# A change to a kernel

A Trainium2 kernel in raw Bass. Each change is traced through the code before it is run; then its result is given, and at the end why.

## The inputs

From the reference program:

~~~python
kernel_name = 'mk_seq_postln_d1_jaxref_r8_8279a6'
~~~

The reference program's inputs, by name, type and shape:

~~~text
L0_attn_hidden_states: float32 [8, 512, 256]
L0_attn_Wq: float32 [256, 256]
L0_attn_Wk: float32 [256, 256]
L0_attn_Wv: float32 [256, 256]
L0_attn_Wo: float32 [256, 256]
L0_attn_Wg1: float32 [8, 256]
L0_attn_Wg2: float32 [256, 8]
L0_attn_o_norm_weight: float32 [8]
L0_ffn_shared_w1: float32 [2, 256, 176]
L0_ffn_shared_b1: float32 [2, 176]
L0_ffn_shared_w2: float32 [2, 176, 256]
L0_ffn_shared_b2: float32 [2, 256]
L0_ffn_routed_w1: float32 [16, 256, 176]
L0_ffn_routed_b1: float32 [16, 176]
L0_ffn_routed_w2: float32 [16, 176, 256]
L0_ffn_routed_b2: float32 [16, 256]
L0_ffn_centroids: float32 [16, 256]
L0_ffn_bias: float32 [16]
~~~

## The kernel

This version passes the check below. Parts that the changes do not touch are left out, as marked.

~~~python
from contextlib import ExitStack
import concourse.bass as bass
from concourse import mybir
from concourse.alu_op_type import AluOpType as ALU
ACT = mybir.ActivationFunctionType
AX = mybir.AxisListType
F32 = mybir.dt.float32
F16 = mybir.dt.float16
BF16 = mybir.dt.bfloat16
I32 = mybir.dt.int32
P = 128
B, S, D = 8, 512, 256
H, HD = 32, 8
CHUNK, TOPK = 32, 4
NCH = S // CHUNK
NT = S // P
KT = D // P
CPT = P // CHUNK
HG = 4
NG = H // HG
SLOTS = 4
HW = 64
CR = SLOTS * HD
QW = D + D + D + HD
NE, NS, DF, KR = 16, 2, 176, 4
FS, FR = NS * DF, NE * DF
NSH = 3
CHUNKS = [(0, P), (P, P), (2 * P, FS - 2 * P)] + [(FS + P * i, P) for i in range(FR // P)]
NC = len(CHUNKS)
# ... lines 30 to 35 left out
OFF = 2.0 ** 15
ROOT = 0x5F3759DF
# ... lines 38 to 46 stand in the diff
G_ID, G_CQ, G_CK, G_W = 0, 128, 256, 384
ROW_G1, ROW_GT = 32, 64
def build(nc, xT_d, x_d, wa_d, wg2_d, wo_d, w1_d, w2_d, cent_d, b2_d, cf_d, ch_d, cg_d, one_d, out_d):
    with ExitStack() as ctx:
        def sb(name, shape, dt=F32):
            return ctx.enter_context(nc.sbuf_tensor(name, shape, dt))
        def sem(name):
            return ctx.enter_context(nc.semaphore(name))
        W1 = sb("W1", [P, 2, KT, FS + FR], F16)
        W2 = sb("W2", [P, 2, NC, D], F16)
        WA = sb("WA", [P, KT, QW])
        WO = sb("WO", [P, KT, D])
        CENT = sb("CENT", [P, 2, KT, NE], F16)
        ROWS = sb("ROWS", [P, FR], F16)
        B2 = ROWS[ROW_GT:ROW_GT + NE + NS, 0:2 * D].bitcast(F32)
        WG2 = ROWS[ROW_G1:ROW_G1 + HD, 0:2 * D].bitcast(F32)
        onehot = ROWS[0:2 * NE, :]
        CF = sb("CF", [P, C_W])
# ... lines 65 to 71 stand in the diff
        rot = UK[:, 4096:6144].rearrange("p (t c) -> p t c", t=NT)
        EQ = UQ[:, 0:4096].bitcast(F16).rearrange("p (t h w) -> p t h w", t=NT, h=H)
        PT = (UK[:, 0:HG * SW].rearrange("p (h w) -> p h w", h=HG),
              UQ[:, :].rearrange("p (h w) -> p h w", h=HG))
        ropeb = sb("ropeb", [P, 2 * D])
# ... lines 77 to 82 stand in the diff
        rep = sb("rep", [P, H, TOPW])
        cbias = sb("cbias", [P, NT, H, NCH], F16)
# ... lines 85 to 91 stand in the diff
        CM = sb("CM", [P, H, SW // CHUNK])
        cmf = CM[:, :, :].rearrange("p h c -> p (h c)")
# ... lines 94 to 96 left out
        vst = sb("vst", [P, NT, HG, 32])
# ... lines 98 to 102 left out
        x1n = sb("x1n", [P, NT, D])
# ... lines 104 to 113 left out
        GR = sb("GR", [P, S])
        gT = GR[ROW_GT:ROW_GT + NE + NS, :]
        g1T = GR[ROW_G1:ROW_G1 + HD, :]
# ... lines 117 to 119 left out
        PS = ctx.enter_context(nc.psum_tensor("PS", [P, 8, 512], F32))
        PSH = PS[:, :, :].bitcast(F16)
        BK_H, BK_G, BK_Y = 4, 5, 6
        BK_PV, BK_OT = 4, 5
# ... lines 124 to 134 left out
        ind = CH[:, H_IND:H_IND + 64].rearrange("p (t n) -> p t n", t=NT)
        identb = CG[:, G_ID:G_ID + P]
# ... lines 137 to 143 stand in the diff
        dve_w = sem("dve_w")
        s_xT = sem("s_xT")
        s_x = sem("s_x")
        s_out = sem("s_out")
# ... lines 148 to 155 left out
        dve_kb = sem("dve_kb")
# ... lines 157 to 162 left out
        pe_mx = sem("pe_mx")
        dve_cm = sem("dve_cm")
# ... lines 165 to 170 stand in the diff
        act_eg = sem("act_eg")
        pe_sc = sem("pe_sc")
        act_p = sem("act_p")
        pool_v = sem("pool_v")
# ... lines 175 to 177 left out
        dve_otok = sem("dve_otok")
# ... lines 179 to 182 left out
        dve_x1 = sem("dve_x1")
# ... lines 184 to 186 left out
        dve_x1T = sem("dve_x1T")
# ... lines 188 to 199 left out
        dve_out = sem("dve_out")
        def settled_wait(eng, which, count):
            if not isinstance(count, int):
# ... lines 203 to 217 stand in the diff
                             (WO[:, :, :], wo_d.rearrange("(k p) n -> p k n", p=P)),
                             (CENTF[:, :, :], cent_d.rearrange("(k p) n -> p k n", p=P))):
# ... lines 220 to 248 stand in the diff
        def _(pe):
            for credit in (pe_eq2, pe_km, pe_gate, pe_mx, pe_oT):
                pe.sem_inc(credit, 1)
# ... lines 252 to 260 stand in the diff
                for j in range(NT):
                    if j >= 2:
# ... lines 263 to 267 left out
                    for k in range(KT):
                        mm = pe.matmul(PS[:, 2 + j % 2, 0:D], xT[:, k, j * P:(j + 1) * P], WA[:, k, 2 * D:3 * D],
                                       start=(k == 0), stop=(k == KT - 1))
                    mm.then_inc(pe_proj, 1)
            def chunk_gates(b):
# ... lines 273 to 285 left out
                for j, bank in ((1, 3), (2, 0), (3, 1)):
                    for m in range(KT):
                        mm = pe.matmul(PS[:, bank, m * D:(m + 1) * D], qT[:, m, j * P:(j + 1) * P], KB[:, m, :],
                                       start=True, stop=True)
                    mm.then_inc(pe_gate, 1)
            def stack(E, bank, g, done):
                for j in range(NT):
                    for pr in range(2):
# ... lines 294 to 315 stand in the diff
                for k in range(KT):
                    for j in range(NT):
                        mm = pe.transpose(PS[:, 4 + k, j * P:(j + 1) * P], x1n[:, j, k * P:(k + 1) * P], ident)
                    mm.then_inc(pe_x1T, 1)
# ... lines 320 to 343 left out
            def up(m, c, part):
                f0, w = hidden_cols(c)
                if part == 0:
                    pe.wait_ge(act_h, m * NC + c + 1)
                for n in (2 * part, 2 * part + 1):
                    k, (a, e) = n // 3, ((0, 0), (0, 1), (1, 0))[n % 3]
                    mm = pe.matmul(PS[0:w, BK_H, :], W1[:, a, k, bass.ds(f0, w)], x1T[:, e, k, :],
                                   start=(n == 0), stop=(n == 5))
                if part == 2 and isinstance(c, int) and c < NSH:
                    mm.then_inc(pe_h, 1)
            def gate_of(m, c):
                pe.wait_ge(dve_h, m * (NC - NSH) + c - NSH + 1)
                pe.matmul(PS[:, BK_G, :], onehot[:, bass.ds((c - NSH) * P, P)], gTp, start=True, stop=True).then_inc(pe_h, 1)
            def down(m, c, j):
                w = CHUNKS[c][1] if isinstance(c, int) else P
                if j == 0:
                    pe.wait_ge(pool_hp, m * NC + c + 2)
                cc = c if isinstance(c, int) else c
                for a, e in ((0, 0), (0, 1), (1, 0)):
                    last = isinstance(c, int) and c == NC - 1 and (a, e) == (1, 0)
                    slot = c % 2 if isinstance(c, int) else None
                    mm = pe.matmul(PS[:, BK_Y + j // 2, (j % 2) * D:(j % 2 + 1) * D],
                                   hp[0:w, slot, a, j * P:(j + 1) * P],
                                   W2[0:w, e, cc, :], start=False, stop=last, skip_group_check=True)
                if j == NT - 1:
                    mm.then_inc(pe_y, 1)
            def chunk_run(m, first, last, lag):
                for c in range(first, last):
                    for part in range(3):
                        up(m, c, part)
                    if c >= NSH:
                        gate_of(m, c)
                    if c > 0:
                        for j in range(NT):
                            down(m, c - 1, j)
            def turn(b, m):
                if m is not None:
                    x1_transpose(m)
# ... lines 382 to 387 stand in the diff
                        up(m, 0, part)
# ... lines 389 to 395 stand in the diff
                        n = b * NG + i * 2 + u
                        if m is not None:
                            c = Routed(i * 2 + C_TOPK[0] + u, u + C_TOPK[0])
# ... lines 399 to 406 left out
                        stack(EK, 2, i * 2 + u, pe_ek)
                        pe.wait_ge(act_eq, n + 1)
                        stack(EQ, 3, i * 2 + u, pe_eq)
# ... lines 410 to 460 stand in the diff
                        for hh in range(HG):
                            o, w = POFF[t], S - P * t
                            mm = pe.matmul(PS[32 * hh:32 * hh + 32, BK_PV, t * P:S], vst[:, t, hh, :], PT[u][:, hh, o:o + w],
                                           start=(t == 0), stop=(t == NT - 1), tile_position=(0, 32 * hh))
                    mm.then_inc(pe_pv, 1)
                def to_tokens(i, u):
                    n = b * NG + i * 2 + u
                    pe.wait_ge(dve_o, n + 1 + 1)
                    pe.wait_ge(dve_otok, n + 1)
                    for j in range(NT):
# ... lines 471 to 479 stand in the diff
                    outputs(i, 1)
                    to_tokens(i, 1)
                units(0, 0, RING)
# ... lines 483 to 501 stand in the diff
                    mm.then_inc(pe_aT, 1)
                pe.wait_ge(act_aT, (b + 1) * KT)
                for j in range(NT):
                    for k in range(KT):
                        mm = pe.matmul(PS[:, 2 + j // 2, (j % 2) * D:(j % 2 + 1) * D], aT[:, k, j * P:(j + 1) * P],
# ... lines 507 to 509 left out
            class Routed:
                def __init__(self, value, static):
                    self.value, self.slot = value, static % 2
                def before(self):
                    r = Routed(self.value - 1, 0)
                    r.slot = 1 - self.slot
                    return r
            def up_r(m, c, part):
                up(m, c.value, part)
            def down_r(m, c, j):
                if j == 0:
                    pe.wait_ge(pool_hp, m * NC + c.value + 2)
                for a, e in ((0, 0), (0, 1), (1, 0)):
                    mm = pe.matmul(PS[:, BK_Y + j // 2, (j % 2) * D:(j % 2 + 1) * D], hp[:, c.slot, a, j * P:(j + 1) * P],
                                   W2[:, e, bass.ds(c.value, 1), :].rearrange("p o n -> p (o n)"), start=False, stop=False,
                                   skip_group_check=True)
                if j == NT - 1:
                    mm.then_inc(pe_y, 1)
# ... lines 528 to 541 left out
        def _(act):
            for credit in (act_kz, act_eq, act_h):
                act.sem_inc(credit, 1)
            act.sem_inc(act_eq2, 2)
# ... lines 546 to 555 stand in the diff
            nc.scalar.activation(CENT[:, 0], CENTF[:, :, :], ACT.Copy).then_inc(act_w, 1)
            def relu(m, c, slot):
                w = CHUNKS[c][1] if isinstance(c, int) else P
                act.wait_ge(pe_h, m * NC + c + 1)
                act.wait_ge(pool_hp, m * NC + c + 1)
                bias = b1[0:w, c:c + 1] if isinstance(c, int) else b1[:, bass.ds(c, 1)]
                nc.scalar.activation(hr[0:w, :], PS[0:w, BK_H, :], ACT.Relu, bias=bias).then_inc(act_h, 1)
            def high(m, c, slot):
                w = CHUNKS[c][1] if isinstance(c, int) else P
                if isinstance(c, int) and c < NSH:
                    act.wait_ge(act_h, m * NC + c + 2)
                else:
                    act.wait_ge(dve_h, m * (NC - NSH) + c - NSH + 2)
                act.wait_ge(pe_y, m * NC + c + 1)
                nc.scalar.activation(hp[0:w, slot, 0, :], hr[0:w, :], ACT.Copy).then_inc(act_hp, 1)
            def chunks(m, first, last):
                for c in range(first, last):
                    relu(m, c, c % 2)
                    high(m, c, c % 2)
# ... lines 575 to 584 left out
            def gate_rows(m):
                act.wait_ge(pe_gT, m + 1)
                nc.scalar.activation(gTp, PSH[0:2 * NE, BK_Y + 1, 0:S], ACT.Copy).then_inc(act_gT, 1)
                nc.scalar.activation(gT, PS[ROW_GT:ROW_GT + NE + NS, BK_Y, :], ACT.Copy).then_inc(act_gT, 1)
            def turn(b, m):
                if m is not None:
                    x1T_parts(m)
# ... lines 592 to 598 stand in the diff
                    if j == 0:
                        act.wait_ge(pe_pv, b * NG + 2)
                    for E, c0, s0, step in ((EQ, 0, 0, 1), (EK, D, 0, 2)):
                        src = rot[:, j, c0:c0 + D].rearrange("p (h d) -> p h d", h=H).unsqueeze(2).to_broadcast([P, H, 2, HD])
                        dst = E[:, j, :, 0:CR].rearrange("p h (s d) -> p h s d", s=SLOTS)[:, :, s0:s0 + step + 1:step, :]
# ... lines 604 to 609 stand in the diff
                        act.wait_ge(dve_on, b)  if not isinstance(b, int) else None
                    nc.scalar.activation(qT[:, k, :], PS[:, k, :], ACT.Copy).then_inc(act_qT, 1)
                if m is not None:
# ... lines 613 to 626 stand in the diff
                                                 PSH[64 * h:64 * h + 64, 2, :].rearrange("p (a s) -> p a s", a=2),
                                                 ACT.Copy).then_inc(act_kz, 1)
# ... lines 629 to 672 stand in the diff
            turn(0, None)
            with act.Fori(1, B) as b:
# ... lines 675 to 682 left out
        def _(pool):
            for credit in (pool_v, pool_e, pool_hp):
                pool.sem_inc(credit, 1)
            nc.gpsimd.memset(kz[1][:, :, :], 0.0).then_inc(s_one, 1)
            nc.gpsimd.memset(hp[:, :, :, :], 0.0)
            nc.gpsimd.memset(vst[:, :, :, :], 0.0)
            pool.drain()
            nc.gpsimd.memset(vst[:, :, :, HD:HD + 1], 1.0).then_inc(s_init, 1)
            pool.wait_ge(dve_w, 4)
            nc.gpsimd.memset(kz[0][:, :, :], 0.0).then_inc(s_init, 1)
            def low(m, c, slot):
                w = CHUNKS[c][1] if isinstance(c, int) else P
                pool.wait_ge(act_hp, m * NC + c + 1)
                nc.gpsimd.tensor_tensor(hp[0:w, slot, 1, :], hr[0:w, :], hp[0:w, slot, 0, :],
                                        ALU.subtract).then_inc(pool_hp, 1)
            def turn(b, m):
                settled_wait(pool, pe_pv, b * NG + 2)
                nc.gpsimd.memset(EQ[:, :, :, CR:HW], 0.0)
                nc.gpsimd.memset(EK[:, :, :, CR + NCH:HW], 0.0)
                for j in range(NT):
                    nc.gpsimd.tensor_scalar(EK[:, j, :, CR:CR + NCH], ind[:, j:j + 1, :].to_broadcast([P, H, NCH]),
                                            1.0, 0.0, ALU.mult, ALU.add)
                    for n, (E, c0, hi, lo, step) in enumerate(((EQ, 0, 0, 2, 1), (EK, D, 0, 1, 2))):
                        pool.wait_ge(act_e, (b * NT + j) * 2 + n + 1)
                        src = rot[:, j, c0:c0 + D].rearrange("p (h d) -> p h d", h=H).unsqueeze(2).to_broadcast([P, H, 2, HD])
                        e4 = E[:, j, :, 0:CR].rearrange("p h (s d) -> p h s d", s=SLOTS)
                        ins = nc.gpsimd.tensor_tensor(e4[:, :, lo:lo + step + 1:step, :], src,
                                                      e4[:, :, hi:hi + step + 1:step, :], ALU.subtract)
                    ins.then_inc(pool_e, 1)
# ... lines 712 to 722 stand in the diff
                with pool.Fori(0, NG) as g:
                    settled_wait(pool, pe_pv, b * NG + g + 2)
# ... lines 725 to 733 stand in the diff
            for c in range(NC):
                low(B - 1, c, c % 2)
        @block.vector
        def _(dve):
# ... lines 738 to 743 stand in the diff
            nc.vector.memset(sc[:, :, NE:TOPW], PAD)
            nc.vector.tensor_tensor(rep[:, :, 0:NCH], gm_c[:, 0:1, :].to_broadcast([P, H, NCH]),
                                    sm_c[:, 0:1, :].to_broadcast([P, H, NCH]), ALU.max)
            dve.drain()
            nc.vector.tensor_scalar(cbias[:, 0], rep[:, :, 0:NCH], -OFF, None, ALU.max).then_inc(s_init, 1)
# ... lines 749 to 759 left out
            def link(ins):
                dve.drain()
                return ins
            def gated(m, c, slot):
                dve.wait_ge(pe_h, m * NC + c + 1)
                dve.wait_ge(act_h, m * NC + c + 2)
                nc.vector.tensor_tensor(hr[:, :], hr[:, :], PS[:, BK_G, :], ALU.mult).then_inc(dve_h, 1)
# ... lines 767 to 774 left out
            def layernorm(src, dst, done):
                for j in range(NT):
                    nc.vector.bn_stats(st6[:, j, :], src[:, j, :])
                dve.drain()
                for j in range(NT):
                    nc.vector.bn_aggr(mv[:, j, :], st6[:, j, :])
                dve.drain()
                link(nc.vector.tensor_scalar(ms[:, 0:NT], mv[:, :, 1], 1e-5, None, ALU.add))
                root(NT)
                for j in range(NT):
                    nc.vector.tensor_scalar(dst[:, j, :], src[:, j, :], mv[:, j, 0:1], ry[:, j:j + 1],
                                            ALU.subtract, ALU.mult).then_inc(done, 1)
# ... lines 787 to 811 left out
            def finish(m):
                dve.wait_ge(pe_y, (m + 1) * NC + 2)
                for i in range(2):
                    xs = x1n[:, 2 * i:2 * i + 2, :].rearrange("p t d -> p (t d)")
# ... lines 816 to 823 stand in the diff
                    x1T_parts(m)
                for j in range(NT):
                    dve.wait_ge(pe_proj, b * NT + j + 1)
                    if j == 0:
                        dve.wait_ge(pe_pv, b * NG + 2)
                        dve.wait_ge(pe_oT, b * NG + 1)
# ... lines 830 to 850 left out
                for j, bank in ((1, 3), (2, 0), (3, 1)):
                    dve.wait_ge(pe_gate, b * 3 + j + 1)
                    nc.vector.tensor_tensor(gmask[:, :, 0:NCH], PS[:, bank, :].rearrange("p (h n) -> p h n", n=NCH),
                                            gm_c[:, j:j + 1, :].to_broadcast([P, H, NCH]), ALU.add).then_inc(dve_gm, 1)
                    dve.drain()
# ... lines 856 to 866 stand in the diff
                    link(nc.vector.tensor_scalar(rep[:, :, 0:NCH], rep[:, :, 0:NCH], BIG, OFF, ALU.is_gt, ALU.mult))
# ... lines 868 to 892 stand in the diff
                    link(nc.vector.scalar_tensor_tensor(out=rep[:, :, 0:w], in0=cbias[:, j, :, 0:w], scalar=UNIT,
                                                        in1=CM[:, :, MOFF[j] // CHUNK:MOFF[j] // CHUNK + w],
                                                        op0=ALU.mult, op1=ALU.add))
                    link(nc.vector.tensor_reduce(negm[:, :], rep[:, :, 0:w], AX.X, ALU.max, negate=True))
                    link(nc.vector.tensor_scalar(negm[:, :], negm[:, :], 1.0 / UNIT, None, ALU.mult))
                    if j == 0:
                        dve.wait_ge(pe_eq, (b + 1) * NG)
# ... lines 900 to 907 stand in the diff
                    dve.wait_ge(pe_oT, n + 1)
# ... lines 909 to 918 left out
                link(nc.vector.scalar_tensor_tensor(out=ms[:, :], in0=rt[:, :], scalar=HD * 1e-6, in1=ms[:, :],
                                                    op0=ALU.mult, op1=ALU.add))
# ... lines 921 to 938 stand in the diff
                    nc.vector.tensor_tensor(x1n[:, 2 * i:2 * i + 2, :].rearrange("p t d -> p (t d)"), PS[:, 2 + i, :],
                                            x[:, 2 * i:2 * i + 2, :].rearrange("p t d -> p (t d)"), ALU.add).then_inc(dve_x1, 1)
                dve.drain()
# ... lines 942 to 1012 left out
~~~

## The check

Each version is built for the chip and then run in the instruction-level simulator with its race detector on. The run must end, and the outputs must be finite and agree with the reference within bounds. A version can fail by a data race, a semaphore race, a deadlock, NaN or inf, wrong values, a read of memory that it has not written, or a refusal by the build. The simulator fills memory that was never written with NaN and refuses most reads of bytes that still belong to an earlier tile. The race detector takes semaphore waits and drains, with what follows from them, as order. Queue order serves between TensorE's matmuls and transposes, except in the row-tile case below; on another engine it does not order a compute instruction's write after an earlier compute instruction's read, whatever the distance. It also counts as data races, when nothing orders them, two engines on one PSUM bank and 32-partition quadrant, reads included; two matmuls from different row tiles of one tiling mode into one bank and quadrant; and two Pool instructions in which different Q7 cores both read or both write the same 16 partitions, the cores being counted from each operand's start partition. A wait on an engine's compute instruction covers its earlier compute instructions. Most reads of SBUF or PSUM bytes last written under another tensor's name are refused, padding included.

## Change 1, to the kernel above

~~~diff
--- before.py
+++ after.py
@@ -38,9 +38,16 @@
 MOFF = {3: 0, 2: 512, 0: 896, 1: 1024}
 POFF = {0: 0, 1: 512, 3: 896, 2: 1024}
 SW = 1280
-NU = 20
-RING = 4
-C_FIRST, C_TOPK, C_MAX, C_BIAS, C_OUT = (0, 3), (3, 11), (11, 19), (19, 22), (22, 25)
+NU = 5
+TU = NG * NU
+RING = 2
+C_FIRST, C_TOPK, C_MAX, C_BIAS = (0, 3), (3, 11), (11, 23), (23, 25)
+MAX_STEPS = 2
+MU = TU // MAX_STEPS
+MC = (C_MAX[1] - C_MAX[0]) // MAX_STEPS
+DEALT = [(c, part) for c in range(MC) for part in range(8)]
+def dealt(u):
+    return DEALT[u * len(DEALT) // MU:(u + 1) * len(DEALT) // MU]
 C_ID, C_COS, C_SIN, C_AVG, C_BM, C_GM, C_SM, C_ONW, C_RB, C_B1 = 0, 128, 144, 160, 164, 180, 244, 308, 309, 325
 C_W = C_B1 + NC
 H_ID, H_IND, H_W = 0, 128, 192
@@ -65,7 +72,6 @@
         CH = sb("CH", [P, H_W], F16)
         CG = sb("CG", [P, G_W], BF16)
         xT = sb("xT", [P, KT, S])
-        x = xT[:, :, :].rearrange("p k s -> p (k s)").rearrange("p (t d) -> p t d", t=NT)
         UK = sb("UK", [P, 6144])
         UQ = sb("UQ", [P, HG * SW])
         EK = UK[:, 0:4096].bitcast(F16).rearrange("p (t h w) -> p t h w", t=NT, h=H)
@@ -77,6 +83,7 @@
         KB = ropeb[:, :].rearrange("p (k d) -> p k d", k=KT)
         osb = ropeb
         v = sb("v", [P, NT, D])
+        x = v
         qT = sb("qT", [P, KT, S])
         eg = qT[:, :, :].rearrange("p k s -> p (k s)").rearrange("p (t d) -> p t d", t=NT)
         gmask = sb("gmask", [P, H, TOPW])
@@ -85,7 +92,6 @@
         qET = sb("qET", [P, H // 2, S], F16)
         qf = qET[:, :, :].rearrange("p a s -> p (a s)").bitcast(F32)
         aT = qf[:, 0:1024].rearrange("p (k s) -> p k s", k=KT)
-        yout = qf[:, 1024:2048].rearrange("p (t d) -> p t d", t=NT)
         sq = qf[:, 2048:3072].rearrange("p (h d) -> p h d", d=HD)
         kz = (sb("kz0", [P, H // 2, S], F16),
               sb("kz1", [P, H // 2, S], F16))
@@ -137,7 +143,7 @@
         causal_q = CG[:, G_CQ:G_CQ + P]
         causal_k = CG[:, G_CK:G_CK + P]
         s_const = sem("s_const")
-        s_w = sem("s_w")
+        s_w = [sem(f"s_w{n}") for n in range(4)]
         s_init = sem("s_init")
         s_one = sem("s_one")
         act_w = sem("act_w")
@@ -165,6 +171,7 @@
         dve_bias = sem("dve_bias")
         pe_eq2 = sem("pe_eq2")
         act_eq2 = sem("act_eq2")
+        dve_eq2 = sem("dve_eq2")
         pe_g1 = sem("pe_g1")
         act_g1 = sem("act_g1")
         pe_g = sem("pe_g")
@@ -203,15 +210,12 @@
                 count = eng.to_reg(count)
                 eng.wait_ge(s_one, 1)
             eng.wait_ge(which, count)
-        def max_blocks(u):
-            return (((0, 3),), ((0, 2), (0, 0)), ((0, 1), (1, 1)), ((1, 3),), ((1, 2), (1, 0)))[u]
-        def prob_blocks(u):
-            return (((0, 0),), ((0, 1), (0, 3)), ((0, 2), (1, 2)), ((1, 0),), ((1, 1), (1, 3)))[u]
         block = ctx.enter_context(nc.Block())
         NCONST = 10
         @block.sync
         def _(sp):
             sp.sem_inc(s_out, 16)
+            sp.dma_start(xT[:, :, :], xT_d[0:1].rearrange("o (k p) s -> p (o k) s", p=P)).then_inc(s_xT, 16)
             for dst, src in ((CF[:, :], cf_d), (CH[:, :], ch_d), (CG[:, :], cg_d),
                              (WA[:, :, :], wa_d.rearrange("(k p) n -> p k n", p=P)),
                              (WG2, wg2_d), (B2, b2_d), (onehot, one_d),
@@ -220,29 +224,29 @@
                 sp.dma_start(dst, src).then_inc(s_const, 16)
             w1_v = w1_d.rearrange("(k p) n -> k p n", p=P)
             w2_v = w2_d.rearrange("(c p) n -> p c n", p=P)
-            sp.dma_start(UK[:, 0:FS + FR], w1_v[0]).then_inc(s_w, 16)
-            sp.wait_ge(s_w, 16)
-            sp.dma_start(UQ[:, 0:FS + FR], w1_v[1]).then_inc(s_w, 16)
-            sp.wait_ge(s_w, 32)
-            sp.dma_start(qf[:, 0:13 * D].rearrange("p (c n) -> p c n", n=D), w2_v[:, 0:13]).then_inc(s_w, 16)
-            sp.wait_ge(s_w, 48)
             k0f = kz[0][:, :, :].rearrange("p a s -> p (a s)").bitcast(F32)
-            sp.dma_start(k0f[:, 0:12 * D].rearrange("p (c n) -> p c n", n=D), w2_v[:, 13:NC]).then_inc(s_w, 16)
+            sp.dma_start(UK[:, 0:FS + FR], w1_v[0]).then_inc(s_w[0], 16)
+            sp.dma_start(UQ[:, 0:FS + FR], w1_v[1]).then_inc(s_w[1], 16)
+            sp.dma_start(qf[:, 0:13 * D].rearrange("p (c n) -> p c n", n=D), w2_v[:, 0:13]).then_inc(s_w[2], 16)
+            sp.dma_start(k0f[:, 0:12 * D].rearrange("p (c n) -> p c n", n=D), w2_v[:, 13:NC]).then_inc(s_w[3], 16)
             def load_xT(b):
-                settled_wait(sp, dve_x1, b * 2 + 1)
                 sp.dma_start(xT[:, :, :], xT_d[bass.ds(b, 1)].rearrange("o (k p) s -> p (o k) s", p=P)).then_inc(s_xT, 16)
             def load_x(b):
-                settled_wait(sp, pe_g1, b + 1)
-                sp.dma_start(x, x_d[bass.ds(b, 1)].rearrange("o (t p) d -> p (o t) d", p=P)).then_inc(s_x, 16)
+                settled_wait(sp, pool_v, (b + 1) * NG + 1)
+                sp.dma_start(x[:, :, :], x_d[bass.ds(b, 1)].rearrange("o (t p) d -> p (o t) d", p=P)).then_inc(s_x, 16)
             def store(b):
                 settled_wait(sp, dve_out, (b + 1) * NT)
-                sp.dma_start(out_d[bass.ds(b, 1)].rearrange("o (t p) d -> p (o t) d", p=P), yout).then_inc(s_out, 16)
-            load_xT(0)
+                sp.dma_start(out_d[bass.ds(b, 1)].rearrange("o (t p) d -> p (o t) d", p=P), x1n[:, :, :]).then_inc(s_out, 16)
+            sp.wait_ge(pe_g1, 1)
+            load_xT(1)
             load_x(0)
-            with sp.Fori(1, B) as b:
-                load_xT(b)
+            with sp.Fori(1, B - 1) as b:
+                settled_wait(sp, pe_g1, b + 1)
+                load_xT(b + 1)
+                store(b - 1)
                 load_x(b)
-                store(b - 1)
+            store(B - 2)
+            load_x(B - 1)
             store(B - 1)
             sp.wait_ge(s_out, 16 * B + 16)
         @block.tensor
@@ -252,9 +256,6 @@
             pe.sem_inc(pe_y, 2)
             pe.sem_inc(pe_pv, 2)
             pe.wait_ge(s_const, 16 * (NCONST - 1))
-            pe.wait_ge(s_init, 3)
-            pe.wait_ge(act_w, 5)
-            pe.wait_ge(dve_w, 6)
             def project(b):
                 pe.wait_ge(s_xT, 16 * b + 16)
                 pe.wait_ge(dve_x1, 2 * b + 1)
@@ -294,22 +295,22 @@
                         mm = pe.transpose(PSH[:, bank, pr * S + j * P:pr * S + (j + 1) * P],
                                           E[:, j, bass.ds(g * HG + 2 * pr, 2), :].rearrange("p h w -> p (h w)"), identh)
                 mm.then_inc(done, 1)
-            def score_unit(g8, u, by_key):
-                pair = g8 * 4 + u // 5
-                blocks = (prob_blocks if by_key else max_blocks)(u % 5)
-                for n, (hh, t) in enumerate(blocks):
+            def score_unit(g, r, d, by_key):
+                flat = PS[:, 2 * r:2 * r + 2, :].rearrange("p a c -> p (a c)")
+                off, wide = (POFF, (0, 1, 3)) if by_key else (MOFF, (3, 2, 0))
+                narrow = 2 if by_key else 1
+                blocks = [(d, t, off[t]) for t in wide] if d < HG else [(h, narrow, h * 256) for h in range(HG)]
+                for h, t, o in blocks:
+                    pair = bass.ds(g * 2 + h // 2, 1)
                     if by_key:
-                        w = S - P * t
-                        o = POFF[t] % 512 if t != 2 else 256 * hh
-                        lhsT, rhs, diag = kz[hh][:, bass.ds(pair, 1), t * P:(t + 1) * P], qET[:, bass.ds(pair, 1), t * P:S], o
+                        w, diag = S - P * t, o
+                        lhsT, rhs = kz[h % 2][:, pair, t * P:(t + 1) * P], qET[:, pair, t * P:S]
                     else:
-                        w = P * (t + 1)
-                        o = MOFF[t] % 512 if t != 1 else 256 * hh
-                        lhsT, rhs, diag = qET[:, bass.ds(pair, 1), t * P:(t + 1) * P], kz[hh][:, bass.ds(pair, 1), 0:w], o + w - P
-                    pe.matmul(PS[:, u % RING, o:o + w], lhsT.rearrange("p o s -> p (o s)"), rhs.rearrange("p o s -> p (o s)"),
+                        w, diag = P * (t + 1), o + P * t
+                        lhsT, rhs = qET[:, pair, t * P:(t + 1) * P], kz[h % 2][:, pair, 0:w]
+                    pe.matmul(flat[:, o:o + w], lhsT.rearrange("p o s -> p (o s)"), rhs.rearrange("p o s -> p (o s)"),
                               start=True, stop=False)
-                    mm = pe.matmul(PS[:, u % RING, diag:diag + P], identb, causal_k if by_key else causal_q,
-                                   start=False, stop=True)
+                    mm = pe.matmul(flat[:, diag:diag + P], identb, causal_k if by_key else causal_q, start=False, stop=True)
                 mm.then_inc(pe_sc if by_key else pe_mx, 1)
             def x1_transpose(m):
                 pe.wait_ge(dve_ln, (m + 1) * NT)
@@ -382,6 +383,11 @@
                 project(b)
                 if m is not None:
                     router(m)
+                    pe.wait_ge(dve_x1T, (m + 1) * KT)
+                for k in range(KT):
+                    mm = pe.matmul(PS[ROW_G1:ROW_G1 + HD, BK_G, :], WA[:, k, 3 * D:QW], xT[:, k, :], start=(k == 0),
+                                   stop=(k == KT - 1), tile_position=(0, ROW_G1))
+                mm.then_inc(pe_g1, 1)
                 chunk_gates(b)
                 if m is not None:
                     for part in range(3):
@@ -389,7 +395,11 @@
                     gate_rows(m)
                     open_outputs(m)
                     chunk_run(m, 1, C_FIRST[1], 1)
-                pe.wait_ge(dve_kb, (b + 1) * KT)
+                if m is None:
+                    pe.wait_ge(s_init, 3)
+                    pe.wait_ge(act_w, 5)
+                    pe.wait_ge(dve_w, 6)
+                pe.wait_ge(act_g1, b + 1)
                 settled_wait(pe, dve_gm, b * 3 + 1)
                 with pe.Fori(0, NG // 2) as i:
                     for u in range(2):
@@ -410,51 +420,44 @@
                 pe.wait_ge(act_kz, (b + 1) * 2 * NG + 1)
                 pe.wait_ge(act_eq, (b + 1) * NG + 1)
                 settled_wait(pe, dve_gm, (b + 1) * 3)
-                with pe.Fori(0, NG // 2) as i:
-                    for u in range(NU):
-                        pe.wait_ge(dve_cm, b * 4 * NU + i * NU + u + 1)
-                        score_unit(i, u, False)
-                        half, s = divmod(u, NU // 2)
-                        if m is not None:
-                            c = Routed(i * 2 + C_MAX[0] + half, half + C_MAX[0])
-                            if s < 3:
-                                up_r(m, c, s)
-                            elif s == 3:
+                with pe.Fori(0, MAX_STEPS) as i:
+                    for u in range(MU):
+                        pe.wait_ge(dve_cm, b * TU + i * MU + u + 1)
+                        score_unit(i * (NG // MAX_STEPS) + u // NU, u % RING, u % NU, False)
+                        for cc, part in dealt(u) if m is not None else ():
+                            c = Routed(i * MC + C_MAX[0] + cc, cc + C_MAX[0])
+                            if part < 3:
+                                up_r(m, c, part)
+                            elif part == 3:
                                 gate_of(m, c.value)
-                            elif s < 4 + NT:
-                                down_r(m, c.before(), s - 4)
-                pe.wait_ge(dve_cm, (b + 1) * 4 * NU + RING)
-                for k in range(KT):
-                    mm = pe.matmul(PS[ROW_G1:ROW_G1 + HD, 0, :], WA[:, k, 3 * D:QW], xT[:, k, :], start=(k == 0),
-                                   stop=(k == KT - 1), tile_position=(0, ROW_G1))
-                mm.then_inc(pe_g1, 1)
-                if m is not None:
-                    chunk_run(m, C_BIAS[0], C_BIAS[0] + 1, 1)
-                pe.wait_ge(act_g1, b + 1)
-                for j in range(NT):
-                    mm = pe.matmul(PS[:, 1 + j // 2, (j % 2) * D:(j % 2 + 1) * D], g1T[:, j * P:(j + 1) * P], WG2,
+                            else:
+                                down_r(m, c.before(), part - 4)
+                pe.wait_ge(dve_cm, (b + 1) * TU + RING)
+                for j in range(NT):
+                    mm = pe.matmul(PS[:, j // 2, (j % 2) * D:(j % 2 + 1) * D], g1T[:, j * P:(j + 1) * P], WG2,
                                    start=True, stop=True, tile_position=(ROW_G1, 0))
                     if j % 2:
                         mm.then_inc(pe_g, 1)
                 if m is not None:
-                    chunk_run(m, C_BIAS[0] + 1, C_BIAS[1], 1)
+                    chunk_run(m, *C_BIAS, 1)
                     for j in range(NT):
                         down(m, C_BIAS[1] - 1, j)
                 settled_wait(pe, dve_bias, (b + 1) * NT)
-                with pe.Fori(0, NG // 2) as i:
-                    for u in range(2):
-                        if u == 0:
-                            pe.wait_ge(act_eg, (b + 1) * NT)
-                        pe.wait_ge(act_eq2, b * NG + i * 2 + u + 1)
-                        stack(EQ, 3 - 3 * u, i * 2 + u, pe_eq2)
-                settled_wait(pe, act_eq2, (b + 1) * NG + 2)
+                with pe.Fori(0, NG // 4) as i:
+                    for u in range(4):
+                        if u == 2:
+                            pe.wait_ge(act_eg, 2 * b + 2)
+                        pe.wait_ge(dve_eq2 if u % 2 else act_eq2, b * (NG // 2) + i * 2 + u // 2 + 1)
+                        stack(EQ, (2, 3, 0, 1)[u], i * 4 + u, pe_eq2)
+                pe.wait_ge(act_eq2, (b + 1) * (NG // 2) + 2)
+                settled_wait(pe, dve_eq2, (b + 1) * (NG // 2) + 2)
                 def units(i, first, last):
                     for u in range(first, last):
-                        pe.wait_ge(act_p, b * 4 * NU + i * NU + u + 1)
-                        score_unit(i, u, True)
+                        pe.wait_ge(act_p, b * TU + i * 2 * NU + u + 1)
+                        score_unit(i * 2 + u // NU, u % RING, u % NU, True)
                 def outputs(i, u):
                     n = b * NG + i * 2 + u
-                    pe.wait_ge(act_p, b * 4 * NU + i * NU + (u + 1) * NU // 2 + RING)
+                    pe.wait_ge(act_p, b * TU + (i * 2 + u + 1) * NU + RING)
                     pe.wait_ge(pool_v, n + 1 + 1)
                     pe.wait_ge(dve_o, n + 1)
                     for t in range(NT):
@@ -471,9 +474,9 @@
                         mm = pe.transpose(PS[:, BK_OT, j * P:(j + 1) * P], osb[:, j * P:(j + 1) * P], ident)
                     mm.then_inc(pe_oT, 1)
                 def prob_step(i, more):
-                    units(i, RING, NU // 2 + RING)
+                    units(i, RING, NU + RING)
                     outputs(i, 0)
-                    units(i, NU // 2 + RING, NU)
+                    units(i, NU + RING, 2 * NU)
                     to_tokens(i, 0)
                     if more:
                         units(i + 1, 0, RING)
@@ -483,19 +486,8 @@
                 with pe.Fori(0, NG // 2 - 1) as i:
                     prob_step(i, True)
                 prob_step(NG // 2 - 1, False)
-                if m is not None:
-                    pe.wait_ge(dve_otok, (b + 1) * NG + 1)
-                    for c in range(*C_OUT):
-                        for part in range(3):
-                            up(m, c, part)
-                        gate_of(m, c)
-                        if c > C_OUT[0]:
-                            for j in range(NT):
-                                down(m, c - 1, j)
-                    for j in range(NT):
-                        down(m, NC - 1, j)
                 pe.wait_ge(dve_on, b + 1)
-                pe.wait_ge(act_p, (b + 1) * 4 * NU + RING)
+                pe.wait_ge(act_p, (b + 1) * TU + RING)
                 for k in range(KT):
                     for j in range(NT):
                         mm = pe.transpose(PS[:, k, j * P:(j + 1) * P], sq[:, j * H + 16 * k:j * H + 16 * k + 16, :].rearrange("p h d -> p (h d)"), ident)
@@ -546,10 +538,10 @@
             act.wait_ge(s_const, 16 * (NCONST - 1))
             nc.scalar.activation(negm[:, 0:1], CF[:, 0:1], ACT.Exp).then_inc(act_p, RING)
             for n in range(2):
-                act.wait_ge(s_w, 16 * (n + 1))
+                act.wait_ge(s_w[n], 16)
                 nc.scalar.activation(W1[:, 0, n, :], (UK, UQ)[n][:, 0:FS + FR], ACT.Copy).then_inc(act_w, 1)
             for n, (c0, c1) in enumerate(((0, 13), (13, NC))):
-                act.wait_ge(s_w, 16 * (n + 3))
+                act.wait_ge(s_w[n + 2], 16)
                 src = qf if n == 0 else kz[0][:, :, :].rearrange("p a s -> p (a s)").bitcast(F32)
                 nc.scalar.activation(W2[:, 0, c0:c1, :].rearrange("p c n -> p (c n)"), src[:, 0:(c1 - c0) * D],
                                      ACT.Copy).then_inc(act_w, 1)
@@ -592,7 +584,7 @@
                 for j in range(NT):
                     act.wait_ge(pe_proj, b * NT + j + 1)
                     if j == 0:
-                        act.wait_ge(pool_v, b * NG + 1)
+                        act.wait_ge(dve_x1, 2 * b + 1)
                     nc.scalar.activation(v[:, j, :], PS[:, 2 + j % 2, 0:D], ACT.Copy).then_inc(act_v, 1)
                 for j in range(NT):
                     act.wait_ge(dve_rope, b * NT + j + 1)
@@ -604,6 +596,8 @@
                         nc.scalar.activation(dst, src, ACT.Copy).then_inc(act_e, 1)
                 if m is not None:
                     route(m)
+                act.wait_ge(pe_g1, b + 1)
+                nc.scalar.activation(g1T, PS[ROW_G1:ROW_G1 + HD, BK_G, :], ACT.Copy).then_inc(act_g1, 1)
                 for k in range(KT):
                     act.wait_ge(pe_qT, b * KT + k + 1)
                     if k == 0:
@@ -613,14 +607,12 @@
                     chunks(m, 0, 1)
                     gate_rows(m)
                     chunks(m, 1, C_FIRST[1])
-                    settled_wait(act, s_out, 16 * m + 16)
                 with act.Fori(0, NG // 2) as i:
                     for u in range(2):
                         n = b * NG + i * 2 + u
                         if m is not None:
                             c = i * 2 + C_TOPK[0] + u
                             relu(m, c, (C_TOPK[0] + u) % 2)
-                            high(m, c, (C_TOPK[0] + u) % 2)
                         act.wait_ge(pe_ek, n + 1)
                         for h in range(2):
                             nc.scalar.activation(kz[h][64 * h:64 * h + 64, bass.ds(i * 4 + u * 2, 2), :],
@@ -629,44 +621,40 @@
                         act.wait_ge(pe_eq, n + 1)
                         nc.scalar.activation(qET[:, bass.ds(i * 4 + u * 2, 2), :],
                                              PSH[:, 3, :].rearrange("p (a s) -> p a s", a=2), ACT.Copy).then_inc(act_eq, 1)
-                if m is not None:
-                    with act.Fori(0, NG // 2) as i:
-                        for u in range(2):
-                            c = i * 2 + C_MAX[0] + u
+                        if m is not None:
+                            high(m, c, (C_TOPK[0] + u) % 2)
+                if m is not None:
+                    with act.Fori(0, MAX_STEPS) as i:
+                        for u in range(MC):
+                            c = i * MC + C_MAX[0] + u
                             relu(m, c, (C_MAX[0] + u) % 2)
                             high(m, c, (C_MAX[0] + u) % 2)
-                act.wait_ge(pe_g1, b + 1)
-                nc.scalar.activation(g1T, PS[ROW_G1:ROW_G1 + HD, 0, :], ACT.Copy).then_inc(act_g1, 1)
-                if m is not None:
-                    chunks(m, C_BIAS[0], C_BIAS[0] + 1)
-                for j in range(NT):
-                    act.wait_ge(pe_g, 2 * b + j // 2 + 1)
-                    nc.scalar.activation(eg[:, j, :], PS[:, 1 + j // 2, (j % 2) * D:(j % 2 + 1) * D], ACT.Exp,
+                for i in range(2):
+                    act.wait_ge(pe_g, 2 * b + i + 1)
+                    nc.scalar.activation(eg[:, 2 * i:2 * i + 2, :].rearrange("p t d -> p (t d)"), PS[:, i, :], ACT.Exp,
                                          scale=-1.0).then_inc(act_eg, 1)
                 if m is not None:
-                    chunks(m, C_BIAS[0] + 1, C_BIAS[1])
-                act.wait_ge(pe_mx, (b + 1) * 4 * NU + 1)
+                    chunks(m, *C_BIAS)
+                act.wait_ge(pe_mx, (b + 1) * TU + 1)
+                with act.Fori(0, NG // 4) as i:
+                    for u in (0, 2):
+                        act.wait_ge(pe_eq2, b * NG + i * 4 + u + 1 + 1)
+                        nc.scalar.activation(qET[:, bass.ds((i * 4 + u) * 2, 2), :],
+                                             PSH[:, (2, 3, 0, 1)[u], :].rearrange("p (a s) -> p a s", a=2),
+                                             ACT.Copy).then_inc(act_eq2, 1)
                 with act.Fori(0, NG // 2) as i:
-                    for u in range(2):
-                        act.wait_ge(pe_eq2, b * NG + i * 2 + u + 1 + 1)
-                        nc.scalar.activation(qET[:, bass.ds(i * 4 + 2 * u, 2), :],
-                                             PSH[:, 3 - 3 * u, :].rearrange("p (a s) -> p a s", a=2), ACT.Copy).then_inc(act_eq2, 1)
-                with act.Fori(0, NG // 2) as i:
-                    for u in range(NU):
-                        half, s = divmod(u, NU // 2)
-                        act.wait_ge(pe_sc, b * 4 * NU + i * NU + u + 1)
-                        if s == 0:
+                    for u in range(2 * NU):
+                        half, d = divmod(u, NU)
+                        act.wait_ge(pe_sc, b * TU + i * 2 * NU + u + 1)
+                        if d == 0:
                             act.wait_ge(pe_pv, b * NG + i * 2 + half + 1)
-                        h0 = 2 * (s // 5)
-                        if u % 5 == 2:
-                            dst = PT[half][:, h0:h0 + 2, 1024:SW]
-                            src = PS[:, u % RING, :].rearrange("p (a c) -> p a c", a=2)
+                        src = PS[:, 2 * (u % RING):2 * (u % RING) + 2, :].rearrange("p a c -> p (a c)")
+                        if d < HG:
+                            dst = PT[half][:, d, 0:1024]
                         else:
-                            hh, o = h0 + (u % 5) // 3, 0 if u % 5 in (0, 3) else 512
-                            dst, src = PT[half][:, hh, o:o + 512], PS[:, u % RING, :]
+                            dst = PT[half][:, :, 1024:SW]
+                            src = src.rearrange("p (h c) -> p h c", h=HG)
                         nc.scalar.activation(dst, src, ACT.Exp, scale=SCALE).then_inc(act_p, 1)
-                if m is not None:
-                    chunks(m, *C_OUT)
                 for k in range(KT):
                     act.wait_ge(pe_aT, b * KT + k + 1)
                     nc.scalar.activation(aT[:, k, :], PS[:, k, :], ACT.Copy).then_inc(act_aT, 1)
@@ -712,11 +700,12 @@
                 if m is not None:
                     for c in range(*C_FIRST):
                         low(m, c, c % 2)
-                    for first, last in (C_TOPK, C_MAX):
+                    for (first, last), steps in ((C_TOPK, NG // 2), (C_MAX, MAX_STEPS)):
+                        n = (last - first) // steps
                         pool.drain()
-                        with pool.Fori(0, (last - first) // 2) as i:
-                            for u in range(2):
-                                low(m, i * 2 + first + u, (first + u) % 2)
+                        with pool.Fori(0, steps) as i:
+                            for u in range(n):
+                                low(m, i * n + first + u, (first + u) % 2)
                     for c in range(*C_BIAS):
                         low(m, c, c % 2)
                 settled_wait(pool, act_v, (b + 1) * NT)
@@ -725,9 +714,6 @@
                     vg = v[:, :, bass.ds(g * HG * HD, HG * HD)].rearrange("p t (h d) -> p t h d", h=HG)
                     ones = vst[:, :, :, HD:HD + 1].to_broadcast([P, NT, HG, HD])
                     nc.gpsimd.tensor_tensor(vst[:, :, :, 0:HD], vg, ones, ALU.mult).then_inc(pool_v, 1)
-                if m is not None:
-                    for c in range(*C_OUT):
-                        low(m, c, c % 2)
             turn(0, None)
             with pool.Fori(1, B) as b:
                 turn(b, b - 1)
@@ -738,6 +724,7 @@
             for credit in (dve_x1, dve_z, dve_o, dve_otok, dve_h):
                 dve.sem_inc(credit, 1)
             dve.sem_inc(dve_cm, RING)
+            dve.sem_inc(dve_eq2, 2)
             dve.wait_ge(s_const, 16 * (NCONST - 1))
             nc.vector.memset(gmask[:, :, NCH:TOPW], PAD)
             nc.vector.memset(gext[:, :, NE:NE + NS], 1.0)
@@ -816,8 +803,7 @@
                     nc.vector.scalar_tensor_tensor(out=xs, in0=xs, scalar=2.0, in1=PS[:, BK_Y + i, :],
                                                    op0=ALU.mult, op1=ALU.add).then_inc(dve_z, 1)
                 dve.drain()
-                settled_wait(dve, s_out, 16 * m + 16)
-                layernorm(x1n, yout, dve_out)
+                layernorm(x1n, x1n, dve_out)
                 dve.drain()
             def turn(b, m):
                 if m is not None:
@@ -856,11 +842,14 @@
                     for h in range(H):
                         nc.vector.max(top8[:, h, :], gmask[:, h, 0:NCH])
                     dve.drain()
+                    if m is not None and j > 1:
+                        gated(m, c, c % 2)
+                        c += 1
                     link(nc.vector.memset(top8[:, :, TOPK - 1:8], PAD))
                     for q in range(4):
                         for h in range(8 * q, 8 * q + 8):
                             nc.vector.match_replace(rep[:, h, :], top8[:, h, :], gmask[:, h, :], CHOSEN)
-                        if m is not None and c < C_TOPK[1] and q % 2:
+                        if m is not None and j > 1 and q % 2:
                             gated(m, c, c % 2)
                             c += 1
                     dve.drain()
@@ -868,25 +857,27 @@
                     link(nc.vector.tensor_tensor(rep[:, :, 0:NCH], rep[:, :, 0:NCH],
                                                  sm_c[:, j:j + 1, :].to_broadcast([P, H, NCH]), ALU.add))
                     link(nc.vector.tensor_scalar(cbias[:, j], rep[:, :, 0:NCH], -OFF, None, ALU.max))
+                    if m is not None and j == 1:
+                        gated(m, c, c % 2)
+                        c += 1
                 while m is not None and c < C_TOPK[1]:
                     gated(m, c, c % 2)
                     c += 1
                 settled_wait(dve, pe_gate, (b + 1) * 3 + 1)
-                with dve.Fori(0, NG // 2) as i:
-                    for u in range(NU):
-                        dve.wait_ge(pe_mx, b * 4 * NU + i * NU + u + 1 + 1)
-                        h0 = i * 8 + 2 * (u // 5)
-                        src = PS[:, u % RING, :].rearrange("p (c k) -> p c k", k=CHUNK)
-                        if u % 5 == 2:
-                            dst = CM[:, bass.ds(h0, 2), 32:40]
-                            src = PS[:, u % RING, :].rearrange("p (a c k) -> p a c k", a=2, k=CHUNK)
+                with dve.Fori(0, MAX_STEPS) as i:
+                    for u in range(MU):
+                        dve.wait_ge(pe_mx, b * TU + i * MU + u + 1 + 1)
+                        h0, d = (i * (NG // MAX_STEPS) + u // NU) * HG, u % NU
+                        src = PS[:, 2 * (u % RING):2 * (u % RING) + 2, :].rearrange("p a (c k) -> p (a c) k", k=CHUNK)
+                        if d < HG:
+                            dst = CM[:, bass.ds(h0 + d, 1), 0:32].rearrange("p o c -> p (o c)")
                         else:
-                            o = 0 if u % 5 in (0, 3) else 16
-                            dst = CM[:, bass.ds(h0 + (u % 5) // 3, 1), o:o + 16].rearrange("p o c -> p (o c)")
+                            dst = CM[:, bass.ds(h0, HG), 32:40]
+                            src = src.rearrange("p (h c) k -> p h c k", h=HG)
                         nc.vector.tensor_reduce(dst, src, AX.X, ALU.max).then_inc(dve_cm, 1)
-                        half, s = divmod(u, NU // 2)
-                        if m is not None and s == 5:
-                            gated(m, i * 2 + C_MAX[0] + half, (C_MAX[0] + half) % 2)
+                        for cc, part in dealt(u - 1) if m is not None and u else ():
+                            if part == 3:
+                                gated(m, i * MC + C_MAX[0] + cc, (C_MAX[0] + cc) % 2)
                 dve.drain()
                 for j in range(NT):
                     w = CPT * (j + 1)
@@ -900,8 +891,20 @@
                     nc.vector.tensor_tensor(EQ[:, j, :, CR:CR + NCH], cbias[:, j],
                                             negm[:, :].unsqueeze(2).to_broadcast([P, H, NCH]), ALU.add).then_inc(dve_bias, 1)
                     dve.drain()
-                    if m is not None and j < C_BIAS[1] - C_BIAS[0]:
-                        gated(m, C_BIAS[0] + j, (C_BIAS[0] + j) % 2)
+                    if m is not None and j % 2:
+                        gated(m, C_BIAS[0] + j // 2, (C_BIAS[0] + j // 2) % 2)
+                with dve.Fori(0, NG // 4) as i:
+                    for u in (1, 3):
+                        dve.wait_ge(pe_eq2, b * NG + i * 4 + u + 1 + 1)
+                        nc.vector.tensor_copy(qET[:, bass.ds((i * 4 + u) * 2, 2), :],
+                                              PSH[:, (2, 3, 0, 1)[u], :].rearrange("p (a s) -> p a s", a=2)).then_inc(dve_eq2, 1)
+                if m is not None:
+                    finish(m)
+                dve.drain()
+                settled_wait(dve, act_eg, (b + 1) * 2)
+                e2 = eg.rearrange("p t d -> p (t d)")
+                link(nc.vector.tensor_scalar(e2, e2, 1.0, None, ALU.add))
+                link(nc.vector.reciprocal(e2, e2))
                 with dve.Fori(0, NG) as g:
                     n = b * NG + g
                     dve.wait_ge(pe_pv, n + 1 + 2)
@@ -921,18 +924,9 @@
                 link(nc.vector.tensor_scalar(ms[:, :], ms[:, :], 1.0 / HD, None, ALU.mult))
                 root(NT * H)
                 link(nc.vector.tensor_tensor(u8, u8, ry[:, :].unsqueeze(2).to_broadcast([P, NT * H, HD]), ALU.mult))
-                dve.wait_ge(act_eg, (b + 1) * NT)
-                e2 = eg.rearrange("p t d -> p (t d)")
-                link(nc.vector.tensor_scalar(e2, e2, 1.0, None, ALU.add))
-                if m is not None:
-                    gated(m, C_OUT[0], C_OUT[0] % 2)
-                link(nc.vector.reciprocal(e2, e2))
-                if m is not None:
-                    for c in range(C_OUT[0] + 1, C_OUT[1]):
-                        gated(m, c, c % 2)
                 nc.vector.tensor_tensor(sq, u8, e2.rearrange("p (h d) -> p h d", d=HD), ALU.mult).then_inc(dve_on, 1)
                 if m is not None:
-                    finish(m)
+                    settled_wait(dve, s_out, 16 * m + 32)
                 dve.wait_ge(s_x, 16 * b + 16)
                 for i in range(2):
                     dve.wait_ge(pe_att, 2 * b + i + 1)
~~~

### Trace

1. Inventory of the diff, in order.
- Constants: NU 5, TU 40, RING 2 (two-bank slots), MAX_STEPS 2, MU 20, MC 6, `dealt`; C_OUT gone, C_MAX (11,23), C_BIAS (23,25).
- Buffers: `x` becomes `v`; `yout` goes, and the output is normalised in `x1n`.
- Semaphores: `s_w` becomes four; `dve_eq2` is new; helper tables go.
- sync: xT loaded first, four weight loads unchained, load and store order and guards changed.
- tensor: start-up waits moved; `score_unit` on `flat`; g1 matmul moved to bank 5; max loop, gate matmuls (banks 0,1), EQ restack (2,3,0,1), prob loop; C_OUT removed.
- scalar: v guard, g1T copy, `high` moved, eg in two, even qET copies, wider exps.
- gpsimd: loop splits. vector: gated places, wide reductions, odd qET copies, earlier `finish`, eg arithmetic, `s_out` wait.

2. Score geometry. For max, MOFF puts t=3 at 0..511, t=2 at 512..895, t=0 at 896..1023; no matmul crosses a 512 boundary. Diagonals are `o + P * t` = 384, 768, 896. The narrow unit uses h*256 with diagonal +128. By key: t=0 at 0..511, t=1 at 512..895, t=3 at 896..1023, diagonals at `o`. Does `start=True` on a second block of a bank spoil the first? Each block's diagonal add follows its own start at once, and only bits are cleared afterwards, as the Trainium skill's PSUM page states; the data remain.

3. Evacuation shapes. For d<4 the reduction gives 32 chunk maxima into `CM[..., 0:32]`; for d=4, `(h c) k` gives 4x8 into columns 32:40. Exps write 1024 columns into `PT[half][:, d, 0:1024]`, then 4x256 into 1024:1280. All 1280 columns of each head are covered. Heads d map to pair g*2+d//2 and kz[d%2], as stacked.

4. Ring. At unit n, PE waits `dve_cm` >= n+1 with credit 2, so units 0..n-2 are reduced. Slots are u%2, and MU=20 and the prob step of 10 are even, so parity survives each trip. DVE waits `pe_mx` >= n+2 with credit 1, hence unit n. Prob: `outputs(i,0)` needs exps 0..4, with units to 6 issued. `outputs(i,1)` needs all ten, issued already. PT[half] reuse waits `pe_pv` n+1 with credit 2, hence output n-2, issued before the matching units.

5. Can dealt parts deadlock? 48 entries over 20 units: part 3 falls at indices 3,11,19,27,35,43, in u=1,4,8,11,14,18. DVE does `dealt(u - 1)`: gated at u=2,5,9,12,15,19. None is lost at u=20. PE's next gate_of, at least three units later, needs the previous gated, whose reduction PE has already fed. Slot parity holds, since MC=6 is even. The last routed chunk is 11+6+5=22 and its down is 21; `chunk_run(23,25)` then does down 22 and 23, and the tail down 24.

6. Top-k gated count: one at j=1, three at j=2, three at j=3, then the while loop supplies the eighth (the start value of c is left out; C_TOPK has 8). On ScalarE `high(c)` follows the EQ copy of its step; PE's left-out down stands before the stacks, and the next step's down of c needs only that earlier `high`. No cycle.

7. Bias and finish. DVE does gated 23 at j=1 and 24 at j=3; `dve_bias` of j=3 is raised before gated 24. PE runs chunks 23 and 24 and down 24 before waiting on `dve_bias`. `finish` waits `pe_y` (m+1)*25+2, all issued by then. Banks 4 and 5 pass to PV and OT only after down 24 waited for `pool_hp`, which follows relu and gated 24.

8. g1 in bank 5. x1 transposes used banks 4 and 5; `pe.wait_ge(dve_x1T, (m + 1) * KT)` precedes g1. The next writer, `gate_of(3)`, comes after `pe.wait_ge(act_g1, b + 1)`; chunks 0..2 have no gate matmul. Do router or the K-mean matmul use bank 5? Those lines are left out. Output partitions 32..39 match column tile 32. The later gate matmuls to banks 0,1 follow `dve_cm` (b+1)*40+2.

9. Removed `dve_kb` wait: gate matmuls read `KB`, so the left-out part must already wait for it; `dve_gm` b*3+1 then follows these matmuls and frees bank 3.

10. `x = v`. load_x(b) waits `pool_v` (b+1)*8+1, with credit 1: all eight gathers are done, and these follow act_v. ScalarE's next v write waits `dve_x1` 2b+1, both reads of x in turn b-1, themselves behind `s_x`. Reads and both writers are ordered. xT is reloaded after `pe_g1`, its last PE reader; the next project waits 16b+16.

11. `x1n` as output. `finish` writes, drains, and layernorm drains between statistics and the in-place write. store(m) waits `dve_out`. The next write of x1n follows `s_out` >= 16m+32, credit 16 plus m+1 stores. SP order in turn b is load_xT(b+1), store(b-1), load_x(b); `finish` precedes the attention outputs, so the store cannot hold back an x that DVE already awaits. The final count is 16*8+16, matched.

12. Restack. Even stacks wait `act_eq2` 4b+k+1 with credit 2, so even copy k-2 is done, the last user of bank 2 or 0; odd ones match with banks 3,1. Bank 0 waits `act_eg` 2b+2. DVE's write of qET follows its last `pe_mx` wait, 40(b+1)+1, so score reads are over. The prob scores wait for both counts. PSUM fp16 reads and SBUF fp16 writes are legal on VectorE.

13. eg: two increments per turn, DVE waits (b+1)*2, and ScalarE's next qT write waits `dve_on`.

14. Start-up. With PE no longer waiting at the top, who protects staging? UK and UQ hold columns 0..3167. Rope writes from 4096. ScalarE writes EK/EQ after `dve_rope`, which follows DVE's weight work; gpsimd passed `dve_w` 4 first; qET and kz writes come after PE's moved waits. Each `s_w[n]` wait is 16 on its own semaphore. ScalarE's v write could precede DVE's CENTF read, if CENTF aliased v; that definition is left out. DVE's own weight waits are left out as well.

15. Weighing. No printed line leads to a failure. The riskiest new access is the x DMA into `v`, closed by the `pool_v` wait and `act.wait_ge(dve_x1, 2*b+1)`; next is g1 in bank 5, closed by `dve_x1T` and `act_g1`. Remaining doubt lies in unseen start-up and router lines. The forecast is a pass.

Verdict before the run: it passes the check (chance of passing: 75 in 100).

### Result

The version failed with a data race.

~~~text
RaceCondition: Single-core race (core 0)
READ(vst) without proper synchronization with prior op WRITE(vst) which is Pool instruction #8, but this READ is only synchronized with Pool instructions through #7.
Prior Instruction I-5417 :  PL Memset out=[dt.float32@vst_set+8:[[512, 128], [32, 16]]] mode=Const constant=1065353216  update:S[s_init]++1
Current Instruction I-5453 :  PL TensorTensor out=[dt.float32@vst_set:[[512, 128], [32, 16], [1, 8]]] in=[dt.float32@v_set:R[Pool_tmp_5460][[1024, 128], [256, 4], [1, 32]], dt.float32@vst_set+8:[[512, 128], [32, 16], [0, 8]]] op=AluOpType.mult  update:S[pool_v]++1
~~~

## Trying a fix

The message sets two Pool instructions against each other: the memset of 1.0 into `vst[:, :, :, HD:HD + 1]` (#8) and the gather reading it as `ones`. Synchronization reaches only #7, the memset of `vst` to 0.0, which the drain before the ones memset covers. In turn 0 the `pe_pv` wait at g=0 needs 2, which PE's credits supply. The `act_e` and `act_v` waits descend from PE's projection. That used to follow `pe.wait_ge(s_init, 3)`, which counts the memset; the change moved this wait behind projection and `chunk_gates`, so the chain no longer contains it. Pool's own completion must be supplied. A drain after the `kz[0]` memset orders both start-up memsets before turn 0 and keeps PE's later wait. The kz writes still follow that wait through the stacks.

~~~diff
--- before.py
+++ after.py
@@ -679,4 +679,5 @@
             pool.wait_ge(dve_w, 4)
             nc.gpsimd.memset(kz[0][:, :, :], 0.0).then_inc(s_init, 1)
+            pool.drain()
             def low(m, c, slot):
                 w = CHUNKS[c][1] if isinstance(c, int) else P
~~~

The drain makes every start-up memset complete before any Pool instruction of turn 0, so the read of `ones` is ordered. It waits only for Pool's own instructions, changes no count and can close no cycle. The remaining risk is another access that relied on PE's early waits for `act_w` 5 or `dve_w` 6, such as staging behind the left-out `CENTF` definition, or a fault later in the run that this early race hid. Chance of passing: 77 in 100.

The patched version passed the check.

The pass confirms that the start-up drain orders the reported pair, and that no second fault was hidden behind it under this check; the patched version was not run on a chip. It cures the fault and keeps the change whole. It gives up only the overlap of the late `kz[0]` memset with Pool's first work of turn 0. A drain directly behind the ones memset would order the same read, but no run tested it.

## Why change 1 failed

The rule that decides, from the stated check and the message, is that Pool queue order alone does not order a read after a write. Before the change, `act_v` carried the memset's completion back to Pool by way of PE's early `s_init` wait. The other drains inside `turn` stand under `if m is not None`, so turn 0 has none.

Both `vst` operands start at partition 0, so the same Q7 core writes and reads each partition. The Trainium skill's GPSIMD page describes stale reads where a different core wrote. Harm on a chip is thus unlikely (not run).

The trace in hindsight. Step 14 went wrong. It asked "With PE no longer waiting at the top, who protects staging?" and followed only the staging buffers and the users of `kz` and `qET`. It did not list the `vst` ones column and DVE's `cbias`, which `s_init` also announces, and never asked whether Pool's own later read relied on PE's wait.

Following `act_v` back through `pe_proj` to the new `project` would have found no `s_init` wait on the printed lines. Lines 263 to 267 of `project` are left out, and the message settles that they supply none that reaches the gather.

Step 10 treated the gathers only as readers of `v` and passed over their `vst` operand. Step 15 therefore named the wrong riskiest places, and its "No printed line leads to a failure" was false: the unordered memset and read are both printed. Its "Remaining doubt lies in unseen start-up and router lines" was false for the same reason. The counts in steps 4, 5, 7, 11 and 12 stand on recounting.

To carry over. When a start-up wait on one engine is moved later, list every write its semaphore announces and retrace each first reader, including readers on the writing engine that were ordered only through the other engine's wait. On Pool, check that a drain, a wait on a semaphore that counts the memset or a later Pool compute instruction, or a chain of waits from another engine that has waited for it stands between an initialising memset and its first read.
